# Conditioned RMS norm, gated feed-forward, quantized down projection and residual

A Trainium2 kernel in Tile, and a series of changes to it. Each change is traced through the code, then its result is given.

The kernel takes four batches of 1024 tokens through a conditioned norm, an up projection in 16 groups of 128 hidden units (`NJ` = 16), a GELU gate, token-wise rounding, a down projection with rounded weights, and the residual. In batch 0, groups up to 13 are made by `plain_first` and `plain_half` from `XP` in `R[:, 0]`; from group 14 on, `slot` uses seven sub-products per group, with moving operands from `XP` and `T0` in batch 0 and from `t_view(b)` afterwards. `Tokens` objects norm, combine and split a batch's tokens into fp16 high and low parts, and `turn` transposes them by DMA into `t_view(b)`. The PE forms the products in PSUM, while ACT and DVE evacuate them and, with Pool, split and combine. `R`, `H` and `wd` are each reused under several views, and accesses to the same bytes are kept in the order in which the code makes them.

## The inputs

The reference program's inputs, by name, type and shape:

~~~text
x: float32 [4, 1024, 512]
cond_256: float32 [4, 128]
L0_cond_norm_w: float32 [512, 128]
L0_cond_up_w: float32 [4096, 512]
L0_cond_down_w: float32 [512, 2048]
~~~

## The kernel

This version passes the check below. Parts that the changes do not touch are left out, as marked.

~~~python
from contextlib import ExitStack
from itertools import islice, zip_longest
import concourse.bass as bass
import concourse.tile as tile
from concourse import bass_isa, mybir
from concourse.masks import make_identity
from concourse._compat import with_exitstack
F32 = mybir.dt.float32
F16 = mybir.dt.float16
BF16 = mybir.dt.bfloat16
F8 = mybir.dt.float8e4
I32 = mybir.dt.int32
AF = mybir.ActivationFunctionType
ALU = mybir.AluOpType
AX = mybir.AxisListType
PSUM = bass.MemoryType.PSUM
P = 128
EXPONENT = 0x7F800000
MAGIC = 1.5 * 2.0**23
EPS = 1e-6
W_UP = 2.0**12
X_UP = 2.0**8
C_ALL = 7
PLACE = {4: 0, 5: 1, 6: 2, 2: 3, 3: 4, 0: 5, 1: 6}
Y_FROM, Y_TO = 3, 5
W_AT = {
# ... lines 27 to 39 left out
):
    nc = tc.nc
    PE, ACT, DVE, POOL, SP = nc.tensor, nc.scalar, nc.vector, nc.gpsimd, nc.sync
    B, S, D = x.shape
    C = cond.shape[1]
    FF = down_w.shape[1]
    TOK = 512
    HALF = D // 2
    NA = TOK // P
    NK = D // P
    NJ = FF // P
# ... lines 51 to 53 left out
    cpool = ctx.enter_context(tc.tile_pool(name="const", bufs=1))
    sm = ctx.enter_context(tc.tile_pool(name="small", bufs=2))
    wpool = ctx.enter_context(tc.tile_pool(name="work", bufs=2))
    psum = ctx.enter_context(tc.tile_pool(name="psum", bufs=2, space=PSUM))
    ident = cpool.tile([P, P], F32, name="ident")
    neghalf = cpool.tile([P, 4], F32, name="neghalf")
    DVE.memset(neghalf, -0.5)
    emask = cpool.tile([P, 2], I32, name="emask")
    DVE.memset(emask, EXPONENT)
    undo_up = cpool.tile([P, 2], F32, name="undo_up")
    DVE.memset(undo_up, 1.0 / W_UP)
    unmagic = cpool.tile([P, 1], F32, name="unmagic")
    DVE.memset(unmagic, -MAGIC)
    one = cpool.tile([P, 1], F32, name="one")
    DVE.memset(one, 1.0)
    ones = one.to_broadcast([P, P])
    R = cpool.tile([P, 2, NA * 2048], F32, name="R")
    M_AT = NA * C_ALL * HALF
    NSLOT = NJ + 2
    H = cpool.tile([P, NSLOT, 2, TOK], F32, name="H")
    wd = cpool.tile([P, 2, 4, NJ // 2, P], BF16, name="wd")
    wd8 = wd.bitcast(F8).rearrange("p c k j (o y) -> p c k j o y", y=2)
    SXY = cpool.tile([P, 2, 7, 2, HALF], F16, name="SXY")
# ... lines 77 to 89 left out
    rows_dram = tc.dram_tile([NK * B, P], F32, name="rows_dram")
    def t_view(b):
        v = R[:, b % 2].bitcast(F16)[:, : NA * C_ALL * 2 * HALF]
        return v.rearrange("p (a c l k t) -> p a c l k t", a=NA, c=C_ALL, l=2, k=2)
    def q_view(b):
        v = R[:, b % 2].bitcast(BF16)
        return v.rearrange("p (a h j t) -> p a h j t", a=NA, h=2, j=NJ)
    def m_view(b, h):
        return R[:, b % 2, M_AT + TOK * h : M_AT + TOK * (h + 1)]
    XP = R[:, 0, 0:4096].bitcast(F16)
    XP = XP.rearrange("p (l k t) -> p l k t", l=2, k=NK)
# ... lines 101 to 104 left out
    FAST = NJ - 2
    T0 = wd.bitcast(F16).rearrange("p a b c d -> p (a b c d)")
    T0 = T0.rearrange("p (c l k t) -> p c l k t", c=4, l=2, k=2)
    def s_tile(g):
        if g >= NJ:
            return SXY[:, (g + 1) % 2]
        return S_more if g % 3 == 2 else SXY[:, g % 3]
    def h_slots(g, n=1):
        s = g % NSLOT
        return H[:, s : s + n]
    def pow2_floor(t):
        ti = t.bitcast(I32)
        m = emask[: t.shape[0], : t.shape[-1]]
        DVE.tensor_tensor(ti, ti, m, ALU.bitwise_and)
    def bank(tag, bufs, shape=None, name=None):
        return psum.tile(shape or [P, TOK], F32, name=name or tag, tag=tag, bufs=bufs)
    def po_bank(name, shape=None):
        return bank("po", 3, shape, name)
    scT = cpool.tile([P, NK, B], F32, name="scT")
    dx = cpool.tile([P, B], F32, name="dx")
    ux = cpool.tile([P, B], F32, name="ux")
# ... lines 126 to 130 left out
    def cond_load_rest():
        v = cond[1:].rearrange("b c -> (b c)").partition_broadcast(P)
        ACT.dma_start(out=cb[:, 1:].rearrange("p b c -> p (b c)"), in_=v)
    def cond_first_row():
        pc = bank("B", 1, name="pc")
        PE.matmul(pc[:, :C], ones[:1, :], cn, start=True, stop=True)
        return pc
    def cond_scale(b, rows):
        for k in range(NK):
            DVE.scalar_tensor_tensor(
                dots, nw[:, k], 1.0, rows[:, :C], ALU.mult, ALU.mult, accum_out=scT[:, k, b : b + 1]
            )
# ... lines 143 to 150 left out
    def cond_largest(b0, b1):
        v = scT[:, :, b0:b1]
        DVE.tensor_scalar(v, v, 1.0, None, ALU.add)
        mx = sm.tile([P, B], F32, name=f"mx_{b0}", tag="mx")[:, : b1 - b0]
# ... lines 155 to 158 left out
    def cond_over(mx, b0, b1, tag):
        pm = bank(tag, {"po": 3}.get(tag, 2), [B, P], f"pm_{b0}")[: b1 - b0]
        PE.transpose(pm, mx, ident)
        return pm
    def cond_range_steps(pm, b0, b1):
        n = b1 - b0
        dg = sm.tile([B, B], F32, name=f"dg_{b0}", tag="dg")[:n, :n]
        yield dg
        d4 = sm.tile([B, 1], F32, name=f"d4_{b0}", tag="d4")[:n]
# ... lines 168 to 174 left out
    def cond_range(pm, b0, b1):
        steps = cond_range_steps(pm, b0, b1)
        dg = next(steps)
        in_turn(steps)
        return dg
    def cond_spread(dg, b0, b1, tag):
        n = b1 - b0
        pd = bank(tag, {"po": 3}.get(tag, 2), [P, B], f"pd_{b0}")[:, :n]
        PE.matmul(pd, ones[:n, :], dg, start=True, stop=True)
        return pd
    def cond_undo(pd, b0, b1):
        DVE.reciprocal(ux[:, b0:b1], pd)
        if b0 == 0:
            DVE.tensor_scalar(scT[:, :, 0], scT[:, :, 0], ux[:, 0:1], None, ALU.mult)
        DVE.tensor_copy(dx[:, b0:b1], pd)
    def cond_rows():
        pr = po_bank("pr", [NK * B, P])
        PE.transpose(pr, scT.rearrange("p k b -> p (k b)"), ident)
        rows = sm.tile([NK * B, P], F32, name="rows", bufs=1)
        DVE.tensor_copy(rows, pr)
        SP.dma_start(out=rows_dram, in_=rows)
    def cond_load_scale(b):
        sc = wpool.tile([P, D], F32, name=f"sc_{b}", tag="sc", bufs=1)
        SP.dma_start(
            out=sc.rearrange("p (k q) -> p k q", k=NK),
            in_=rows_dram.rearrange("(k b) q -> b k q", b=B)[b].partition_broadcast(P),
        )
        return sc
    def cond_bring(b, sc):
        DVE.tensor_scalar(sc, sc, ux[:, b : b + 1], None, ALU.mult)
    sw = cpool.tile([P, NJ, 2], F32, name="sw")
    sg0 = sm.tile([P, NJ, 2], F32, name="sg_0", tag="sg")
    up_v = up_w.rearrange("(t j p) d -> j p t d", t=2, p=P)
    W_SLOT = {1: 12, 2: 13, 0: 14}
    W_EARLY = {3: 11, 4: 6, 5: 7, 6: 9, 7: 10, 8: 11}
    ROW_SLOT = {2: 16, 3: 8, 4: 15, 5: 16}
    iv = {}
    pw = {}
    def wn(j):
        return H[:, W_EARLY.get(j, W_SLOT[j % 3])]
    sf = H[:, 17].rearrange("p t (n f) -> p (t n) f", n=2)
    def w_load(j, ts=(1, 0)):
        if j > 2:
            SP.dma_start(out=wn(j), in_=up_v[j])
            return
        for t in ts:
            SP.dma_start(out=wn(j)[:, t], in_=up_v[j][:, t])
    def w_largest(j, t0=0, t1=2):
        t = slice(t0, t1)
        am = sm.tile([P, 2], F32, name=f"wam_{j}_{t0}", tag="wam")[:, t]
        DVE.tensor_reduce(am, wn(j)[:, t], AX.X, ALU.max, apply_absolute_value=True)
        return am
    def w_factor_steps(j, am, t0=0, t1=2):
# ... lines 228 to 234 left out
        if j not in iv:
            iv[j] = sm.tile([P, 2], F32, name=f"iv_{j}", tag="iv", bufs=3)
        DVE.reciprocal(iv[j][:, t], sw[:, j, t])
    def in_turn(*steps):
        for _ in zip_longest(*steps):
            pass
    def w_factor(j, am, t0=0, t1=2):
        in_turn(w_factor_steps(j, am, t0, t1))
    def w_range(j, t0=0, t1=2):
        w_factor(j, w_largest(j, t0, t1), t0, t1)
# ... lines 245 to 250 left out
    ROWS = 2
    LATE = 6
# ... lines 253 to 260 left out
    def w_turn(j, banks=None, ts=(1, 0)):
        if j not in pw:
            pw[j] = banks or [po_bank(f"pw_{j}_{t}") for t in (1, 0)]
        for t in ts:
# ... lines 265 to 269 left out
    def a_parts(j):
        s = s_tile(j)
        return s[:, 5:7], s[:, 3] if j >= ROWS else A21[:, j % 3], s[:, 4]
    def w_rows(j):
        v = H[:, ROW_SLOT.get(j, 15 + j % 2)].bitcast(F16).rearrange("p t d -> p (t d)")
        n = v.rearrange("p (n w f) -> p n w f", n=4, w=2)
        f = wn(j).rearrange("p t (n f) -> p (t n) f", n=2)
        c = slice(int(j >= FAST), 4)
        ACT.copy(n[:, c, 0], f[:, c])
        DVE.tensor_tensor(n[:, c, 1], f[:, c], n[:, c, 0], ALU.subtract)
        SP.dma_start_transpose(
            s_tile(j)[:, 3 + c.start : 7].rearrange("p n w (k f) -> p (n w k) f", k=2),
# ... lines 282 to 291 left out
    def w_low(j, ts=(1, 0)):
        gate, a21, a22 = a_parts(j)
        g, v = (p.rearrange("p (n f) -> p n f", n=2) for p in pw[j])
        if 1 in ts:
            DVE.tensor_tensor(gate[:, :, 1], g, gate[:, :, 0], ALU.subtract)
        if 0 in ts:
            DVE.tensor_tensor(a21[:, 1], v[:, 0], a21[:, 0], ALU.subtract)
            DVE.tensor_tensor(a22[:, 1], v[:, 1], a22[:, 0], ALU.subtract)
    def s_sums(j, eng=POOL):
        v = wn(j).rearrange("p t (n f) -> p t n f", n=2)
        a11, a12, a21, a22 = v[:, 1, 0], v[:, 1, 1], v[:, 0, 0], v[:, 0, 1]
        eng.tensor_tensor(sf[:, 0], a21, a22, ALU.add)
        eng.tensor_tensor(sf[:, 2], a11, a21, ALU.subtract)
        eng.tensor_tensor(sf[:, 1], sf[:, 0], a11, ALU.subtract)
        eng.tensor_tensor(sf[:, 3], a12, sf[:, 1], ALU.subtract)
    s_rows = {}
    def s_parts(j):
        if j >= FAST:
            if j not in s_rows:
                s_rows[j] = [
                    wpool.tile([P, 2, 2, HALF], F16, name=f"s_rows_{j}_{n}", tag="xr") for n in range(2)
# ... lines 313 to 317 left out
    def s_high(j):
        for s, f in s_parts(j):
            ACT.copy(s[:, :, 0], f)
    def s_low(j, eng):
        for s, f in s_parts(j):
            eng.tensor_tensor(s[:, :, 1], f, s[:, :, 0], ALU.subtract)
    def s_spill(j):
        def out(c0, c1, v):
# ... lines 326 to 330 left out
        if j < ROWS:
            out(0, C_ALL, s)
            return
        if j >= FAST:
            for n in range(2):
                v = s_rows[j][n].rearrange("p c w f -> p (c w f)")
# ... lines 337 to 345 left out
        out(3, 4, A21[:, j % 3 : j % 3 + 1])
    def s_load(g, c0, c1, turn=False):
        s, d = s_tile(g)[:, c0:c1], s_dram[g % NJ, :, c0 * 2 * HALF : c1 * 2 * HALF]
        if turn:
            SP.dma_start_transpose(s.rearrange("p c w (k f) -> p (c w k) f", k=2), d)
        else:
            SP.dma_start(out=s.rearrange("p c w f -> p (c w f)"), in_=d)
    def s_load_x(g, between=()):
        s_load(g, Y_TO, C_ALL)
        for f in between:
            f()
        s_load(g, 0, Y_FROM, True)
    def s_load_y(g):
        s_load(g, Y_FROM + 1, Y_TO)
        s_load(g, Y_FROM, Y_FROM + 1, True)
    wmean = cpool.tile([P, 1], F32, name="wmean")
    wsc = cpool.tile([P, 1], F32, name="wsc")
    wsum = cpool.tile([P, 2 * NK], F32, name="wsum")
    HF = FF // 2
    ND = 2 * NK
    def d_part(n):
        return R[:, 1, n * HF : (n + 1) * HF]
    def d_at(n):
        return n // 4 + 2 * (n % 2), n // 2 % 2, n % 2
    def d_load(n):
        c, u, _ = d_at(n)
        SP.dma_start(out=d_part(n), in_=down_w[c * P : (c + 1) * P, u * HF : (u + 1) * HF])
    def d_sum(n):
        jk = wpool.tile([P, HF], BF16, name=f"djk_{n}", tag="gm", bufs=1)
        ACT.activation(jk, d_part(n), AF.Abs, accum_out=wsum[:, n : n + 1])
    def d_total():
        part = sm.tile([P, 1], F32, name="wpart", bufs=1)
        DVE.tensor_reduce(part, wsum, AX.X, ALU.add)
        return part
    def d_mean(part):
# ... lines 381 to 386 left out
    def d_fetch(n):
        v = wpool.tile([P, HF], F32, name=f"dn_{n}", tag=("xn", "xt", "nx")[n % 3], bufs=1)
# ... lines 389 to 391 left out
    def d_round(n):
        ACT.activation(dn[n], dn[n], AF.Copy, scale=wsc, bias=MAGIC)
    def d_sign(n):
        y = n % 2
        if y == 0:
            tn[n // 2] = wpool.tile([P, HF], BF16, name=f"tn_{n}", tag="xr")
        t8 = tn[n // 2].bitcast(F8).rearrange("p (f y) -> p f y", y=2)
        ACT.activation(t8[:, :, y], dn[n], AF.Sign, bias=unmagic, saturate=False)
    def d_turn(m):
        SP.dma_start_transpose(wd[:, m // 2, m % 2], tn[m])
    def w_block(name):
        k, y = W_AT[name]
        return wd8[:, :, k, :, :, y]
    D_SUMS = [("T1", "B12", "B11"), ("T2", "B22", "T1"), ("T3", "B22", "B12"), ("T4", "B21", "T2")]
    def d_sums(ns):
        for n, c in [(n, c) for n in ns for c in range(2)]:
            o, m, l = (w_block(name) for name in D_SUMS[n])
            DVE.tensor_tensor(o[:, c], m[:, c], l[:, c], ALU.subtract, saturate=False)
    def rsqrt(ssq, rs, eng=POOL):
        eng.tensor_scalar(ssq, ssq, 1.0 / D, EPS, ALU.mult, ALU.add)
        POOL.tensor_tensor(rs, ssq, neghalf[:, : rs.shape[-1]], ALU.pow)
    class Tokens:
        def __init__(self, b, a, at=None, nx_at=None):
            self.b, self.a = b, a
            if at is None:
                if b == 1 and a % 2:
                    v = wpool.tile([P, 2 * TOK], F32, name=f"xa_{b}_{a}", tag="am", bufs=1)
                    self.xn = v.rearrange("p (h d) -> p h d", h=2)
                else:
                    self.xn = wpool.tile([P, 2, D], F32, name=f"xn_{b}_{a}", tag="xn", bufs=1)
                self.xt = wpool.tile([P, 4, HALF], F32, name=f"xt_{b}_{a}", tag="xt", bufs=1)
# ... lines 423 to 427 left out
        def load(self):
            SP.dma_start(out=self.xn, in_=xv[self.b, self.a])
        def norm(self):
            b, a = self.b, self.a
            jk = self.xt.rearrange("p (h n) d -> p h (n d)", h=2)
            ssq = sm.tile([P, 2], F32, name=f"ssq_{b}_{a}", tag="ssq")
            self.rs = sm.tile([P, 2], F32, name=f"rs_{b}_{a}", tag="rs")
# ... lines 435 to 438 left out
            rsqrt(ssq, self.rs)
        def scale(self, sc):
            xn, xt = self.xn, self.xt
            for h in range(2):
                r = self.rs[:, h : h + 1]
                if self.b == 1:
                    DVE.scalar_tensor_tensor(xn[:, h], xn[:, h], r, sc, ALU.mult, ALU.mult)
                else:
                    ACT.activation(xn[:, h], xn[:, h], AF.Copy, scale=r)
                    POOL.tensor_tensor(xn[:, h], xn[:, h], sc, ALU.mult)
            if self.b > 1:
                self.sums()
        def sums(self):
            xn, xt = self.xn, self.xt
            b11, b21 = xn[:, 0, :HALF], xn[:, 0, HALF:]
            b12, b22 = xn[:, 1, :HALF], xn[:, 1, HALF:]
            POOL.tensor_tensor(xt[:, 3], b22, b12, ALU.subtract)
            POOL.tensor_tensor(xt[:, 1], b12, b11, ALU.subtract)
            POOL.tensor_tensor(xt[:, 2], xt[:, 3], b11, ALU.add)
            POOL.tensor_tensor(xt[:, 0], b21, xt[:, 2], ALU.subtract)
        def parts(self):
            nx = self.nx
# ... lines 461 to 465 left out
        def high(self):
            if self.nx_at is None:
                self.nx = wpool.tile(
                    [P, C_ALL, 2, HALF], F16, name=f"nx_{self.b}_{self.a}", tag="nx", bufs=1
                )
            else:
                v = h_slots(self.nx_at, 2).bitcast(F16).rearrange("p s h t -> p (s h t)")
                self.nx = v[:, : C_ALL * 2 * HALF].rearrange(
                    "p (c l d) -> p c l d", c=C_ALL, l=2
                )
            for n, f in self.parts():
                ACT.copy(n[:, :, 0], f)
        def low(self, eng):
            for n, f in self.parts():
                eng.tensor_tensor(n[:, :, 1], f, n[:, :, 0], ALU.subtract)
        def turn(self):
            SP.dma_start_transpose(
                t_view(self.b)[:, self.a].rearrange("p c l k t -> p (c l k) t"),
                self.nx.rearrange("p c l d -> p (c l d)"),
            )
    TERMS = [(w, 1 - w, k) for w in (1, 0) for k in range(2)] + [(0, 0, k) for k in range(2)]
    FIRST = {0: (0, 0), 1: (2, 0), 2: (2, 1)}
    def operand(b, c, l, k):
        if b:
            return t_view(b)[:, :, c, l, k, :]
        if c in FIRST:
            k0, h = FIRST[c]
            v = XP[:, l, k0 + k, h * TOK : (h + 1) * TOK]
        else:
            v = T0[:, c - 3, l, k]
        return v.rearrange("p (a t) -> p a t", t=P)
    def product(c, g, ps, start, stop):
        s = s_tile(g)[:, PLACE[c]]
        s = s.rearrange("p w (k f) -> p w k f", k=2)
        o = ps.rearrange("p (a t) -> p a t", t=P)
        for n, (w, l, k) in enumerate(TERMS):
            PE.matmul(
                o, s[:, w, k, :], operand(g // NJ, c, l, k),
                start=start and n == 0, stop=stop and n == len(TERMS) - 1,
                skip_group_check=True,
            )
    def plain(j, t, h, ps):
        gate, a21, a22 = a_parts(j)
        a = [gate[:, 0], gate[:, 1]] if t else [a21, a22]
        a = [v.rearrange("p w (k f) -> p w k f", k=2) for v in a]
        terms = [(w, 1 - w, k) for k in range(NK) for w in (1, 0)]
        high = [(0, 0, k) for k in range(NK)]
        terms = high + terms if j < 2 else terms + high
        for n, (w, l, k) in enumerate(terms):
            PE.matmul(
                ps, a[k // 2][:, w, k % 2, :], XP[:, l, k, h * TOK : (h + 1) * TOK],
                start=n == 0, stop=n == len(terms) - 1,
            )
    TMP = [R[:, 1, n : n + 2 * TOK].rearrange("p (k t) -> p k t", k=2) for n in (7168, 5376, 3584)]
    def t0_whole(m, k0, h, eng=DVE):
        v = XP[:, :, k0 : k0 + 2, h * TOK : (h + 1) * TOK]
        eng.tensor_tensor(TMP[m], v[:, 0], v[:, 1], ALU.add)
    def t0_sum(o, m, l, op, eng=DVE):
        eng.tensor_tensor(TMP[o], TMP[m], TMP[l], op)
    def t0_high(o, c):
        ACT.copy(T0[:, c, 0], TMP[o])
    def t0_low(o, c, eng=DVE):
        eng.tensor_tensor(T0[:, c, 1], TMP[o], T0[:, c, 0], ALU.subtract)
    sg = {0: sg0}
    def gains(b):
        sg[b] = sm.tile([P, NJ, 2], F32, name=f"sg_{b}", tag="sg")
        DVE.tensor_scalar(sg[b], sw, dx[:, b : b + 1], None, ALU.mult)
    def gain(g, t):
        return sg[g // NJ][:, g % NJ, t : t + 1]
    def h_half(g, h):
        return h_slots(g)[:, 0, h]
    def nothing():
        pass
    WHOLE = 6
    def plain_half(j, h, between=nothing):
        whole = j == WHOLE
        tag = ("po", 3) if whole else ("A", 2) if h or j == 1 else ("B", 1)
        pg = bank(*tag, name=f"pg_{j}_{h}")
        plain(j, 1, h, pg)
        t1 = wpool.tile([P, TOK], F32, name=f"g_{j}_{h}", tag="t1")
        ACT.activation(t1, pg, AF.Gelu, scale=gain(j, 1))
        between()
        pv = bank(*(("po", 3) if whole and not h else ("E", 2)), name=f"pv_{j}_{h}")
        plain(j, 0, h, pv)
        DVE.scalar_tensor_tensor(h_half(j, h), pv, gain(j, 0), t1, ALU.mult, ALU.mult)
    def plain_first(between):
# ... lines 552 to 557 left out
        for n, (t, w, l, k) in enumerate(order):
# ... lines 559 to 562 left out
            PE.matmul(
                ps[t], a[:, w, k % 2, :], XP[:, l, k, :TOK],
                start=w + l + k == 0, stop=l == 1 and k == NK - 1,
            )
        t1 = wpool.tile([P, TOK], F32, name="g_0_0", tag="t1")
# ... lines 568 to 570 left out
    def slot(
        g, x=nothing, y=nothing, z=nothing, early=nothing, mid=(nothing,) * 3, late=nothing
    ):
        up = g < B * NJ
        prev = live.pop(g - 1, None)
        def first_value():
            product(5, g, cur["A"], False, True)
            cur["t2"] = wpool.tile([P, TOK], F32, name=f"t2_{g}", tag="t2")
            ACT.copy(cur["t2"], cur["A"])
        if up:
            cur = live[g] = {}
            cur["A"] = bank("A", 2, name=f"A_{g}")
            product(0, g, cur["A"], True, True)
            pb = bank("B", 1, name=f"B_{g}")
            ACT.copy(pb, cur["A"])
            early()
            cur["E"] = bank("E", 2, name=f"E_{g}")
            product(4, g, cur["E"], True, True)
            cur["v"] = wpool.tile([P, TOK], F32, name=f"v_{g}", tag="v")
            ACT.copy(cur["v"], cur["E"])
            if not prev:
                first_value()
            product(1, g, pb, False, True)
            cur["t1"] = wpool.tile([P, TOK], F32, name=f"t1_{g}", tag="t1")
            ACT.activation(cur["t1"], pb, AF.Gelu, scale=gain(g, 1))
        if prev:
            product(3, g - 1, prev["A"], False, True)
            DVE.scalar_tensor_tensor(
                h_half(g - 1, 0), prev["A"], gain(g - 1, 0), prev["t1"], ALU.mult, ALU.mult
            )
        x()
        if up and prev:
            first_value()
        mid[0]()
        y()
        if prev:
            product(2, g - 1, prev["E"], False, True)
            DVE.tensor_tensor(prev["t2"], prev["E"], prev["t2"], ALU.add)
        mid[1]()
        if prev:
            ACT.activation(prev["t2"], prev["t2"], AF.Gelu, scale=gain(g - 1, 1))
        if up:
            product(6, g, cur["A"], False, True)
            DVE.tensor_tensor(cur["v"], cur["A"], cur["v"], ALU.add)
        mid[2]()
        if prev:
            DVE.scalar_tensor_tensor(
                h_half(g - 1, 1), prev["v"], gain(g - 1, 0), prev["t2"], ALU.mult, ALU.mult
            )
        late()
        z()
    def pair_max(b, i, h):
# ... lines 623 to 627 left out
        def largest():
            gm.append(wpool.tile([P, TOK], F32, name=f"gm_{b}_{i}_{h}", tag="gm", bufs=1))
            DVE.tensor_reduce(gm[0], v, AX.X, ALU.max, apply_absolute_value=True)
        return [largest, lambda: DVE.tensor_tensor(m, m, gm[0], ALU.max)]
    ready = sm.tile([P, 1], F32, name="ready", bufs=1)
    DVE.memset(ready, 0.0)
    def get_ready():
        POOL.partition_all_reduce(ready, ready, P, bass_isa.ReduceOp.max)
    def am_tile(b):
        return wpool.tile([P, 2 * TOK], F32, name=f"am_{b}", tag="am", bufs=1)
    def token_max(b, h, am):
        c = slice(h * TOK, (h + 1) * TOK)
        POOL.partition_all_reduce(am[:, c], m_view(b, h), P, bass_isa.ReduceOp.max)
    def token_scale(h, am):
        c = slice(h * TOK, (h + 1) * TOK)
# ... lines 643 to 645 left out
        def part(n):
            c = slice(n * P, (n + 1) * P)
            return lambda: DVE.reciprocal(am[:, c], am[:, c])
        for n in range(h * NA, (h + 1) * NA):
            yield 0.9, part(n)
    FOLD = 16
    def token_row(h, am):
        few = sm.tile([P, TOK // FOLD], F32, name=f"few_{h}", tag="few")[:FOLD]
# ... lines 654 to 656 left out
    def token_fold(h, few):
        row = wpool.tile([P, TOK], F32, name=f"row_{h}", tag="gm", bufs=1)[0:1]
# ... lines 659 to 662 left out
    def token_spread(b, h, row, am):
        c = slice(h * TOK, (h + 1) * TOK)
        POOL.partition_broadcast(am[:, c], row, P)
        SP.dma_start(out=am_dram[b : b + 1, c], in_=row)
    def token_turn(b, am, h0=0, h1=2):
        c = slice(h0 * TOK, h1 * TOK)
        SP.dma_start(out=am_dram[b : b + 1, c], in_=am[0:1, c])
# ... lines 670 to 673 left out
        def bring():
            DVE.reciprocal(dq[:, n], dq[:, n])
            DVE.tensor_scalar(dq[:, n], dq[:, n], wmean, None, ALU.mult)
        return bring
    def grid_of(b, i, h):
        return h_slots(b * NJ + 2 * i, 2)[:, :, h], q_view(b)[:, :, h, 2 * i : 2 * i + 2]
    def by_tile(v):
        return v.rearrange("p j (a t) -> p a j t", a=NA)
    def quant_scale(b, i, h, s):
        v, _ = grid_of(b, i, h)
        r = s[:, h * TOK : (h + 1) * TOK].rearrange("p (o t) -> p o t", o=1)
        DVE.tensor_tensor(v, v, r.to_broadcast([P, 2, TOK]), ALU.mult)
    def quant_round(b, i, h):
        v, q = grid_of(b, i, h)
        DVE.tensor_scalar(q, by_tile(v), MAGIC, MAGIC, ALU.add, ALU.subtract)
    def quant_up(b, i, h):
        v, _ = grid_of(b, i, h)
        ACT.activation(v, v, AF.Copy, bias=MAGIC)
    def quant_down(b, i, h):
        v, q = grid_of(b, i, h)
        ACT.activation(q, by_tile(v), AF.Copy, bias=-MAGIC)
    def rows_of(b, h, a):
        r = b * S + h * TOK + a * P
        return slice(r, r + P)
    def down_load(b, h, a):
        xr = wpool.tile([P, D], F32, name=f"xr_{b}_{h}_{a}", tag="xr")
        SP.dma_start(out=xr, in_=xf[rows_of(b, h, a), :])
        return xr
# ... lines 702 to 711 left out
    def down_end(b, h, a, po, xr, dq, c=slice(None), eng=SP):
        n = h * NA + a
        DVE.scalar_tensor_tensor(xr, po, dq[:, n : n + 1], xr, ALU.mult, ALU.add)
        eng.dma_start(out=of[rows_of(b, h, a), c], in_=xr)
    class Pair:
        def __init__(self, b, a):
            self.b, self.a = b, a
            self.s = {}
        def part(self, h, u, dt=BF16):
            v = R[:, self.b % 2].bitcast(dt)
            v = v.rearrange("p (a h u n) -> p a h u n", a=NA, h=2, u=2)
            return v[:, self.a, h, u]
        def sum1(self, place):
            self.s[1] = place.bitcast(BF16)
            DVE.tensor_tensor(self.s[1], self.part(1, 0), self.part(1, 1), ALU.add)
        def sums(self, place2=None, place4=None):
            a11, a12, a21 = self.part(0, 0), self.part(0, 1), self.part(1, 0)
            self.s[2] = place2.bitcast(F16) if place2 is not None else self.part(0, 0, F16)
            self.s[4] = place4.bitcast(F16) if place4 is not None else self.part(0, 1, F16)
            DVE.tensor_tensor(a21, a11, a21, ALU.subtract)
            DVE.tensor_tensor(self.s[2], self.s[1], a11, ALU.subtract)
            DVE.tensor_tensor(self.s[4], a12, self.s[2], ALU.subtract)
            self.s[3] = a21
        def product(self, w, name, bank, half, start, stop):
            w = w.rearrange("p (j t) -> p j t", t=P)
            t = w_block(name)
            n = NJ // 2
            for j in range(n):
                m, po = t[:, :, j], bank[:, half * HALF : (half + 1) * HALF]
                po = po.rearrange("p (c o) -> p c o", c=2)
                PE.matmul(
                    po, w[:, j], m, start=start and j == 0, stop=stop and j == n - 1,
                    skip_group_check=True,
                )
# ... lines 746 to 771 left out
        def onto(self, h, v, c):
            n = h * NA + self.a
            xr = self.xrs[h][:, c]
            DVE.scalar_tensor_tensor(xr, v, self.dq[:, n : n + 1], xr, ALU.mult, ALU.add)
    ctx.enter_context(tc.manual_schedule())
    start_t = sm.tile([P, 1], F32, name="start_t", bufs=1)
    eps = sm.tile([P, 1], F32, name="eps", bufs=1)
# ... lines 779 to 788 left out
    ssq0 = sm.tile([P, 8], F32, name="ssq0", bufs=1)
    rs0 = sm.tile([P, 8], F32, name="rs0", bufs=1)
# ... lines 791 to 796 left out
    def rsqrt_root(n, m):
        z = sm.tile([P, m], F32, name=f"newton_{n}", bufs=1)
        ACT.activation(z, ssq0[:, n : n + m], AF.Sqrt, scale=1.0 / D, bias=eps)
        return z
    def rsqrt_steps(n, m, z):
        t, y = ssq0[:, n : n + m], rs0[:, n : n + m]
        ms = sm.tile([P, m], F32, name=f"mean_sq_{n}", bufs=1)
        DVE.reciprocal(y, z)
        yield
        DVE.tensor_scalar(ms, t, 1.0 / D, EPS, ALU.mult, ALU.add)
        yield
        DVE.tensor_tensor(z, y, y, ALU.mult)
        yield
        DVE.scalar_tensor_tensor(z, z, -0.5, ms, ALU.mult, ALU.mult)
        yield
        DVE.scalar_tensor_tensor(y, z, 1.5, y, ALU.add, ALU.mult)
    def first_scale(n, eng):
        r = rs0[:, n : n + 1]
# ... lines 815 to 818 left out
    def first_turn(n, pts):
        for k in range(NK):
            c = (n % NA) * P
            PE.transpose(pts[k][:, c : c + P], X0[:, n, k * P : (k + 1) * P], ident)
    def first_high(h, k, pt):
        c = slice(h * TOK, (h + 1) * TOK)
        ACT.activation(XP[:, 0, k, c], pt, AF.Copy, scale=scT[:, k, 0:1])
    def first_low(h, k, pt, eng=DVE):
        c = slice(h * TOK, (h + 1) * TOK)
        eng.scalar_tensor_tensor(
            XP[:, 1, k, c], pt, scT[:, k, 0:1], XP[:, 0, k, c], ALU.mult, ALU.subtract
        )
    def keep_warm(n):
        pz = bank("A", 2, name="pz")
        for i in range(n):
            PE.matmul(pz, warm[:, :P], warm, start=True, stop=True)
# ... lines 835 to 903 left out
    D_SUM = {0: (4, 5), 1: (6, 7), 2: (2, 3), 3: (0, 1)}
    D_LATE = [
# ... lines 906 to 908 left out
        ((3, "x"), d_sign, 5), ((3, "x"), d_round, 6), ((3, "y"), d_sign, 6),
        ((4, "x"), d_round, 7), ((4, "x"), d_sign, 7),
    ]
    D_MOVES = {
        1: ((d_turn, 0), (d_fetch, 4), (d_fetch, 5)),
        2: ((d_turn, 1), (d_fetch, 6)),
        3: ((d_turn, 2), (d_fetch, 7)),
        5: ((d_turn, 3),),
    }
    T0_STEPS = {
        (4, 0): [lambda: t0_whole(0, 0, 0), lambda: t0_whole(1, 0, 1)],
        (4, 1): [lambda: t0_sum(2, 1, 0, ALU.subtract)],
        (5, 0): [lambda: t0_high(2, 1)],
        (6, 0): [lambda: t0_low(2, 1)],
        (6, 1): [lambda: t0_whole(2, 2, 1, POOL)],
        (8, 0): [lambda: t0_sum(1, 2, 1, ALU.subtract)],
        (8, 1): [lambda: t0_high(1, 3)],
        (9, 1): [lambda: t0_low(1, 3)],
        (10, 0): [lambda: t0_sum(0, 1, 0, ALU.add)],
        (10, 1): [lambda: t0_high(0, 2), lambda: t0_whole(1, 2, 0, POOL)],
        (11, 0): [lambda: t0_low(0, 2)],
        (11, 1): [lambda: t0_sum(1, 1, 0, ALU.subtract)],
        (12, 0): [lambda: t0_high(1, 0), lambda: t0_low(1, 0)],
    }
    D_MEAN = 4
    TOKENS = {5: 0, 7: 1, 9: 2, 11: 3}
    LARGEST = {
        4: ((0, 0), (0, 1)), 5: ((1, 0), (1, 1)), 7: ((2, 0), (2, 1)), 9: ((3, 0), (3, 1)),
        11: ((4, 0), (4, 1)), 13: ((5, 0), (5, 1)), 15: ((6, 0), (6, 1)),
    }
    toks = {}
    def largest(j):
        for i, h in LARGEST.get(j, ()):
            for f in pair_max(0, i, h):
                f()
    def next_tokens(j):
        if j in TOKENS:
            toks[j] = toks[j + 1] = Tokens(1, TOKENS[j])
            toks[j].load()
    def s_all(j):
        s_high(j)
        s_low(j, POOL)
        s_spill(j)
    def first_batch(j, sc):
        if j + 2 <= LATE:
            w_load(j + 4)
        if j >= 3:
            next_tokens(j + 2)
        t = toks.get(j)
        odd = t is not None and j not in TOKENS
        ahead = j + 2 >= FAST
        n = j + 2
        rows = LATE <= n < NJ
        if j + 1 < LATE:
            s_sums(j + 1)
        elif rows:
            s_sums(n, DVE if n > FAST else POOL)
        if j + 3 < NJ:
            w_range(j + 3)
            w_gain(j + 3)
        if j == D_MEAN:
            part = d_total()
# ... lines 971 to 977 left out
        if j + 1 < LATE:
            s_all(j + 1)
        if j + 2 == FAST:
            s_all(FAST)
        if j == 12:
            d_fetch(0)
        if t and not odd:
            t.norm()
        if t and not odd:
            t.scale(sc)
            t.sums()
        if j + 2 > LATE and j + 5 < NJ:
            w_load(j + 5)
        if odd:
            t.high()
            t.low(DVE)
        if odd:
            t.turn()
        plain_half(j, 1)
        for f in T0_STEPS.get((j, 1), ()):
            f()
        if j + 2 > FAST:
            s_all(j + 2)
        if j == 3:
            pd = cond_spread(dg, 1, B, "po")
            cond_undo(pd, 1, B)
            cond_rows()
        if j == D_MEAN:
            d_mean(part)
        own = rows and j + 1 >= LATE and not ahead
        rows = rows and not ahead
        def next_rows():
            if LATE <= j + 3 < NJ:
                w_scale(j + 3)
                w_rows(j + 3)
        if odd:
            next_rows()
        if own:
            s_high(n)
            s_low(n, POOL)
        if not odd:
            next_rows()
        if own:
            s_spill(n)
        elif rows:
            s_sums(n)
            s_all(n)
            w_load(j + 5)
        for n in D_SUM.get(j, ()):
            d_sum(n)
        if j == NJ - 3:
            d_fetch(1)
            s_load_x(NJ)
            s_load_y(NJ)
            d_fetch(2)
    def first_fast(j):
        last = j == NJ - 1
        def x():
            if last:
                d_sign(0)
        def y():
            if last:
                d_round(1)
            else:
                d_round(0)
        def z():
            largest(j)
        slot(j, x, y, z)
        if last:
            s_load_x(j + 2)
            d_fetch(3)
    def second_slot():
        w_turn(1)
        w_high(1)
        first_scale(4, ACT)
        first_scale(5, DVE)
        w_low(1)
    def other_half():
        ptx = [po_bank(f"ptx_1_{k}") for k in range(3)] + [bank("A", 2, name="ptx_1_3")]
        for n in range(NA, 2 * NA):
            first_turn(n, ptx)
        for k in range(NK):
# ... lines 1060 to 1097 left out
    for n in (0, 1):
        d_load(n)
    w_range(5)
    w_gain(5)
    dg = cond_range(pm, 1, B)
    w_rows(4)
    s_all(2)
    s_sums(3)
    for n in D_SUM[1]:
        d_sum(n)
    plain_half(2, 1)
    s_all(3)
    for n in D_SUM[2]:
        d_sum(n)
    for j in range(3, FAST):
        if j == 4:
            sc = cond_load_scale(1)
        if j == 5:
            cond_bring(1, sc)
        first_batch(j, sc if j >= 4 else None)
    for j in range(FAST, NJ):
        first_fast(j)
    PIECES = [
        (0, 0), (0, 1), (1, 0), (1, 1), (2, 0), (2, 1), (3, 1), (4, 1), (5, 1), (6, 1), (7, 1),
        (3, 0), (4, 0), (5, 0), (6, 0), (7, 0),
    ]
    BY_VECTOR = {(0, 0), (0, 1), (1, 0), (4, 0), (6, 0), (7, 0), (7, 1)}
    DOWN = {10: 0, 11: 1, 12: 2, 13: 3}
    SLOT_US = 9.07
    PAIR_US = 6.2 - 5.1
    D_SUM_AT = {(1, 9): ((0,), (2,)), (1, 10): ((1, 3), ())}
    D_SUM_US = 2.3
    OWN_US = 3.0
    class Filler:
        def __init__(self):
            self.items = []
        def add(self, slot, cost, f, due=None):
            self.items.append((slot, cost, f, due))
        def run(self, now, budget):
            n = 0
            while n < len(self.items):
                slot, cost, f, due = self.items[n]
                assert due is None or now <= due, (now, due)
                if slot > now or (cost > budget and due != now):
                    n += 1
                    if slot <= now:
# ... lines 1144 to 1149 left out
    AFTER = {"x": "y", "y": "z"}
# ... lines 1151 to 1155 left out
    def add_pair(dve, act, b, i, h, at, then=None):
        steps = pair_max(b, i, h)
        for n, f in enumerate(steps):
            def go(now, f=f, last=n == len(steps) - 1):
                f()
                if last and then:
                    then(now)
            dve.add(at, 1.25 if n == 0 else 0.72, go)
    def add_pieces(dve, act, b, s, pieces, at):
        for i, h in pieces:
            slot = min(2 * i + 2, min(DOWN) - (2 if h else 1))
            def go(now, i=i, h=h, slot=slot):
# ... lines 1168 to 1170 left out
                else:
                    act.add(after(now), 1.05, lambda now: quant_up(b, i, h), (slot, "y"))
                    act.add(after(now), 1.05, lambda now: quant_down(b, i, h), (slot, "y"))
            cost = 1.29 + (0.8 if (i, h) in BY_VECTOR else 0)
            dve.add(at, cost, go, (slot, "z" if (i, h) in BY_VECTOR else "x"))
    spare = []
    def old_places(a):
        if a == 0:
            v = wpool.tile([P, 2, D], F32, name="sq_0", tag="xn", bufs=1)
            u = wpool.tile([P, 4, HALF], F32, name="sr_0", tag="xt", bufs=1)
            u = u.rearrange("p n d -> p (n d)")
            spare.append(u[:, D:])
            return v[:, 0], v[:, 1], u[:, :D]
        if a == 1:
            v = wpool.tile([P, C_ALL, 2, HALF], F16, name="sq_1", tag="nx", bufs=1)
            v = v.rearrange("p c l d -> p (c l d)").bitcast(F32)
            return [v[:, n * D : (n + 1) * D] for n in range(3)]
        v = h_slots(B * NJ, 2).rearrange("p s h t -> p (s h) t")
        spare.append(v[:, 3])
        return [v[:, n] for n in range(3)]
    state = {}
    for b in range(1, B):
# ... lines 1193 to 1195 left out
        dq = state[b - 1] = sm.tile([P, 2 * NA], F32, name=f"dq_{b}", tag="dq")
        if b == 1:
            for at, f, n in D_LATE:
                act.add(at, 1.1, lambda now, f=f, n=n: f(n))
        last_pair = NJ // 2 - 1
        for h in range(2):
# ... lines 1202 to 1205 left out
        for h in range(2):
            for cost, f in token_scale(h, am):
                dve.add((1, "x"), cost, lambda now, f=f: f())
        add_pieces(dve, act, b - 1, am, PIECES, (2, "x"))
        for i in range(NJ // 2 - 1):
# ... lines 1211 to 1214 left out
        if b + 1 < B:
            sc = cond_load_scale(b + 1)
            bring = lambda b=b, sc=sc: cond_bring(b + 1, sc)
            steps[1, "z"] = [(bring, (0.4, 0))]
            p0 = b * NJ + 12
# ... lines 1220 to 1225 left out
            for a, (at, nx_at, places) in enumerate(plan):
                def make(a=a, at=at, nx_at=nx_at, b=b):
                    toks[a] = Tokens(b + 1, a, at, nx_at)
                    toks[a].load()
                fs = [
                    make,
                    lambda a=a: toks[a].norm(),
                    lambda a=a, sc=sc: toks[a].scale(sc),
                    lambda a=a: toks[a].high(),
                    lambda a=a: toks[a].low(DVE),
                    lambda a=a: toks[a].turn(),
                ]
                costs = ((0, 0), (0, 1.6), (0, 1.5), (0, 2.1), (2.6, 0), (0, 0))
                for place, f, c in zip(places, fs, costs):
                    steps.setdefault(place, []).append((f, c))
        for j in range(NJ):
            g = b * NJ + j
            down = b + 1 < B and j in DOWN
            if down:
                pair, a = pairs[j], DOWN[j]
                xrs = [down_load(b - 1, h, a) for h in range(2)]
            early_sums, late_sums = D_SUM_AT.get((b, j), ((), ()))
            left = SLOT_US + PAIR_US * down - OWN_US + 0.4
            more = D_SUM_US * len(late_sums) + 0.7 * (j + 1 == min(DOWN) and b + 1 < B)
            left -= D_SUM_US * len(early_sums) + more
            mine = {p: [sum(c[e] for _, c in steps.get((j, p), ())) for e in range(2)] for p in "xyz"}
# ... lines 1252 to 1269 left out
            def next_pair():
                if b + 1 < B and j + 1 in DOWN:
                    pairs[j + 1] = Pair(b - 1, DOWN[j + 1])
                    pairs[j + 1].sum1(h_slots(g + 1)[:, 0, 0])
            def more_sums():
                next_pair()
                d_sums(late_sums)
# ... lines 1277 to 1285 left out
            def loads():
# ... lines 1287 to 1291 left out
                if NJ + 1 <= g + 1 < B * NJ:
                    s_load_y(g + 1)
            if b + 1 == B and j in DOWN and DOWN[j] < 3:
                pairs[DOWN[j]] = Pair(b - 1, DOWN[j])
                places = old_places(DOWN[j])
# ... lines 1297 to 1304 left out
            if j == NJ - 1:
                get_ready()
            elif b == 1 and j == 0:
                get_ready()
            slot(g, lambda: run("x"), lambda: run("y"), lambda: run("z"), early, mid)
            if not down:
                loads()
        assert not act.items and not dve.items, (b, dve.items, act.items)
    b = B - 1
    am = am_tile(b)
    dq = sm.tile([P, 2 * NA], F32, name="dq_end", tag="dq")
    last = NJ // 2 - 1
    XO = SXY.rearrange("p s c w f -> p (s c w f)").bitcast(F32)
    OLD_AT = {(0, 1): 1792, (1, 1): 2304, (0, 2): 2816, (1, 2): 0, (0, 3): 512}
# ... lines 1319 to 1327 left out
    old = [pairs[a] for a in range(3)] + [Pair(b - 1, 3)]
    spare.append(XO[:, 1024 : 1024 + D])
    def old_banks(a):
        if a % 2 == 0:
# ... lines 1332 to 1336 left out
    def old_first(a):
        old[a].first(old_banks(a))
    def old_third(a):
        old[a].third([old_x[h, a] for h in range(2)], state[b - 1])
# ... lines 1341 to 1343 left out
    def half_max(h):
        for f in pair_max(b, last, h):
            f()
        token_max(b, h, am)
# ... lines 1348 to 1365 left out
                def rounds(i=i):
                    quant_up(b, i, h)
                    quant_down(b, i, h)
                yield rounds
    XR = R[:, (b - 1) % 2, 0 : 2 * NA * D].rearrange("p (n d) -> p n d", d=D)
    def last_loads():
        for n in range(2 * NA):
            SP.dma_start(out=XR[:, n], in_=xf[rows_of(b, n // NA, n % NA), :])
    work = list(half_steps(0))
    def do(*ns):
        for n in ns:
            work[n]()
# ... lines 1378 to 1433 left out
_INS = ["x", "cond_256", "L0_cond_norm_w", "L0_cond_up_w", "L0_cond_down_w"]
_OUTS = [((4, 1024, 512), "float32")]
def kernel(**inputs):
# ... lines 1437 to 1443 left out
    for name in _INS:
        a = _np.ascontiguousarray(inputs[name])
        arrays[f"in_{name}_dram"] = a
        args.append(nc.dram_tensor(f"in_{name}_dram", a.shape, _mybir.dt.from_np(a.dtype), kind="ExternalInput").ap())
    for i, (shape, dtype) in enumerate(_OUTS):
        dt = _mybir.dt.from_np(_np.dtype(dtype))
        args.append(nc.dram_tensor(f"out_{i}_dram", shape, dt, kind="ExternalOutput").ap())
# ... lines 1451 to 1456 left out
~~~

## The check

Each version is built for the chip and then run in the instruction-level simulator with its race detector on. The run must end, and the outputs must be finite and agree with the reference within bounds. A version can fail by a data race (a PSUM bank conflict among them), a semaphore race, a deadlock, NaN or inf, wrong values, a read of memory that it has not written, or a refusal by the build. The simulator fills memory that was never written with NaN and refuses most reads of bytes that still belong to an earlier tile. Tile gives a tile its slot at its first write; tiles of one tag take their slots in the order in which the code first writes them, while other ready work may be reordered; a deadlock over slots is found when the kernel is built.

## Change 1, to the kernel above

~~~diff
--- before.py
+++ after.py
@@ -497,10 +497,11 @@
     def product(c, g, ps, start, stop):
         s = s_tile(g)[:, PLACE[c]]
         s = s.rearrange("p w (k f) -> p w k f", k=2)
+        tv = t_view(g // NJ)
         o = ps.rearrange("p (a t) -> p a t", t=P)
         for n, (w, l, k) in enumerate(TERMS):
             PE.matmul(
-                o, s[:, w, k, :], operand(g // NJ, c, l, k),
+                o, s[:, w, k, :], tv[:, :, c, l, k, :],
                 start=start and n == 0, stop=stop and n == len(TERMS) - 1,
                 skip_group_check=True,
             )
~~~

The change makes `product` take its moving operand from `t_view(g // NJ)` for every `g`, in place of calling `operand`. Two things are to be checked: whether `tv[:, :, c, l, k, :]` names the data that `operand` returned for every `g` that `slot` passes, and whether all bytes read through `tv` are written, and hold that batch's tokens, by then.

`operand` returns the `t_view(b)` slice when `b` is not 0, so for `g` from 16 on both forms name the same words. `first_fast` also calls `slot` with `g` = 14 and 15, where `g // NJ` is 0. There `operand` returned a slice of `XP` for `c` = 0, 1 and 2, and one of `T0`, which overlays `wd`, for `c` = 3 to 6. `XP` is ordered l, k, t over words 0 to 4095 of `R[:, 0]`; `t_view(0)` is ordered a, c, l, k, t over words 0 to 7167. The slices name different data.

The first matmul of `slot(14)` has the term (1, 0, 0) of `TERMS`. It reads `tv[:, :, 0, 0, 0, :]`, 64 words at each of 0, 1792, 3584 and 5376. The first three lie inside `XP`. Words 5376 to 5439 lie past its end and below `m_view(0, h)`, which starts at 7168.

Those words are block `a` = 3. The line that fills it in this layout is `turn` for batch 2, issued in the later loop `for b in range(1, B)`. No printed line writes words 6912 to 7167, the end of that block, in any layout before `slot(14)`, whose `product(6, 14)` reads them, so the PE reads that part of `R` ahead of its first write.

Verdict: it reads memory that it has not written, or goes out of bounds.

Result: the version read memory that it had not written, or went out of bounds.

~~~text
RuntimeError: Attempt to read data for sbuf tensor R_78 (id: 12) accessed memory that's partially uninitialized
~~~

## Change 2, to the kernel above

~~~diff
--- before.py
+++ after.py
@@ -517,6 +517,7 @@
                 start=n == 0, stop=n == len(terms) - 1,
             )
     TMP = [R[:, 1, n : n + 2 * TOK].rearrange("p (k t) -> p k t", k=2) for n in (7168, 5376, 3584)]
+    TMP.append(H[:, 15])
     def t0_whole(m, k0, h, eng=DVE):
         v = XP[:, :, k0 : k0 + 2, h * TOK : (h + 1) * TOK]
         eng.tensor_tensor(TMP[m], v[:, 0], v[:, 1], ALU.add)
@@ -921,20 +922,19 @@
         (5, 0): [lambda: t0_high(2, 1)],
         (6, 0): [lambda: t0_low(2, 1)],
         (6, 1): [lambda: t0_whole(2, 2, 1, POOL)],
-        (8, 0): [lambda: t0_sum(1, 2, 1, ALU.subtract)],
-        (8, 1): [lambda: t0_high(1, 3)],
-        (9, 1): [lambda: t0_low(1, 3)],
-        (10, 0): [lambda: t0_sum(0, 1, 0, ALU.add)],
-        (10, 1): [lambda: t0_high(0, 2), lambda: t0_whole(1, 2, 0, POOL)],
-        (11, 0): [lambda: t0_low(0, 2)],
-        (11, 1): [lambda: t0_sum(1, 1, 0, ALU.subtract)],
-        (12, 0): [lambda: t0_high(1, 0), lambda: t0_low(1, 0)],
+        (7, 1): [lambda: t0_sum(1, 2, 1, ALU.subtract)],
+        (8, 0): [lambda: t0_high(1, 3)],
+        (9, 0): [lambda: t0_low(1, 3)],
+        (9, 1): [lambda: t0_sum(0, 1, 0, ALU.add)],
+        (10, 0): [lambda: t0_high(0, 2)],
+        (11, 1): [lambda: t0_low(0, 2)],
+        (13, 0): [lambda: t0_whole(3, 2, 0, POOL)],
     }
     D_MEAN = 4
-    TOKENS = {5: 0, 7: 1, 9: 2, 11: 3}
+    TOKENS = {6: 0, 8: 1, 10: 2, 12: 3}
     LARGEST = {
-        4: ((0, 0), (0, 1)), 5: ((1, 0), (1, 1)), 7: ((2, 0), (2, 1)), 9: ((3, 0), (3, 1)),
-        11: ((4, 0), (4, 1)), 13: ((5, 0), (5, 1)), 15: ((6, 0), (6, 1)),
+        4: ((0, 0), (0, 1)), 5: ((1, 0), (1, 1)), 8: ((2, 0), (2, 1)), 10: ((3, 0), (3, 1)),
+        14: ((4, 0), (4, 1), (5, 0), (5, 1)), 15: ((6, 0), (6, 1)),
     }
     toks = {}
     def largest(j):
@@ -952,7 +952,7 @@
     def first_batch(j, sc):
         if j + 2 <= LATE:
             w_load(j + 4)
-        if j >= 3:
+        if j >= 4:
             next_tokens(j + 2)
         t = toks.get(j)
         odd = t is not None and j not in TOKENS
@@ -998,6 +998,8 @@
             f()
         if j + 2 > FAST:
             s_all(j + 2)
+            if odd:
+                t.turn()
         if j == 3:
             pd = cond_spread(dg, 1, B, "po")
             cond_undo(pd, 1, B)
@@ -1035,12 +1037,17 @@
         def x():
             if last:
                 d_sign(0)
+            else:
+                t0_sum(3, 3, 0, ALU.subtract)
         def y():
             if last:
                 d_round(1)
             else:
+                t0_high(3, 0)
                 d_round(0)
         def z():
+            if not last:
+                t0_low(3, 0)
             largest(j)
         slot(j, x, y, z)
         if last:
@@ -1110,11 +1117,11 @@
     for n in D_SUM[2]:
         d_sum(n)
     for j in range(3, FAST):
-        if j == 4:
+        if j == 5:
             sc = cond_load_scale(1)
-        if j == 5:
+        if j == 6:
             cond_bring(1, sc)
-        first_batch(j, sc if j >= 4 else None)
+        first_batch(j, sc if j >= 5 else None)
     for j in range(FAST, NJ):
         first_fast(j)
     PIECES = [
~~~

The change moves the `T0` steps, the token loads and some `pair_max` calls to other slots, puts one temporary in `H[:, 15]`, and adds a `t.turn()` after `s_all`. Two things are to be checked: whether `H[:, 15]` has no other user from `t0_whole(3, 2, 0, POOL)` through `t0_low(3, 0)`, and whether `TMP[0]` keeps its sum until `t0_sum(3, 3, 0, ALU.subtract)` reads it.

`t0_whole(3, 2, 0, POOL)` writes `H[:, 15]` in `first_batch(13)`, and `slot(14)` uses it in `x`, `y` and `z`. `w_rows` stages even `j` from 6 on in slot 15; its last even `j`, 14, comes from `next_rows` in `first_batch(11)`. `w_rows(15)` takes slot 16, `wn` reaches 14 and `sf` is 17. As hidden output, slot 15 is `h_half(15, h)`, written in `slot(16)`. The window is free, and Pool's write is ordered behind the staging DMA's reads.

`TMP[0]` is words 7168 to 8191 of `R[:, 1]` and gets its sum at `(9, 1)`. The turns, now at `j` = 7, 9, 11 and 13, stay below word 7168, and `m_view(1, h)` serves batch 1 from `slot(16)` on, so `t0_sum` in `slot(14)` finds the sum. `TMP[2]` and `TMP[1]`, under blocks 2 and 3, are last read at `(7, 1)` and `(9, 1)`, before the turns at 11 and 13.

The second turn at 13 repeats the same copy before `d_fetch(2)` takes tag "nx". `product(3, 14)` in `slot(15)` is the first reader of `T0[:, 0]`.

Verdict: it passes the check.

Result: the version passed the check.

## Change 3, to the kernel above

~~~diff
--- before.py
+++ after.py
@@ -926,9 +926,10 @@
         (9, 1): [lambda: t0_low(1, 3)],
         (10, 0): [lambda: t0_sum(0, 1, 0, ALU.add)],
         (10, 1): [lambda: t0_high(0, 2), lambda: t0_whole(1, 2, 0, POOL)],
-        (11, 0): [lambda: t0_low(0, 2)],
-        (11, 1): [lambda: t0_sum(1, 1, 0, ALU.subtract)],
-        (12, 0): [lambda: t0_high(1, 0), lambda: t0_low(1, 0)],
+        (11, 1): [lambda: t0_low(0, 2)],
+        (12, 0): [lambda: t0_sum(1, 1, 0, ALU.subtract)],
+        (12, 1): [lambda: t0_high(1, 0)],
+        (13, 0): [lambda: t0_low(1, 0)],
     }
     D_MEAN = 4
     TOKENS = {5: 0, 7: 1, 9: 2, 11: 3}
~~~

The change moves the last four `T0` steps later, so that `t0_high(1, 0)` runs at `(12, 1)` and `t0_low(1, 0)` at `(13, 0)`. Two things are to be checked: whether `T0[:, 0]` is complete before the first `product(3, ...)` reads it, and whether the bytes of `R[:, 1]` under `TMP[1]` keep the difference until both steps have read it.

`T0[:, 0]` is the batch 0 operand for `c` = 3. Its first reader is `product(3, 14)`, which `slot(15)` issues through `prev`. The steps at `(12, 1)` and `(13, 0)` belong to `first_batch(12)` and `first_batch(13)`, both ahead of `slot(14)`. Both halves are written before that read.

`TMP[1]` is words 5376 to 6399 of `R[:, 1]`, and `t_view(1)[:, 3]` is words 5376 to 7167. Key 11 of `TOKENS` puts token tile `a` = 3 in `toks[11]` and `toks[12]`, so `odd` is true at `j` = 12 and `t.turn()` writes that block. In `first_batch` the turn stands first, then `plain_half(j, 1)`, then `for f in T0_STEPS.get((j, 1), ())`. The read by `t0_high(1, 0)` is therefore ordered behind the DMA that replaced the difference.

`ACT.copy` then takes pairs of fp16 token parts as fp32 words. Where the upper half is a high part of magnitude 8 or more, the word reads as at least 2^17, above fp16's 65504, and `T0[:, 0, 0]` in `wd` becomes infinite. `t0_low(1, 0)` reads the same overwritten words afterwards.

Verdict: it produces NaN or inf.

Result: the version produced NaN or inf.

~~~text
NonfiniteError: wd_80 has 64164 nonfinite elements, 48.9532470703125%
~~~
